# A change to a kernel

A Trainium2 kernel in raw Bass. Each change is traced through the code before it is run; then its result is given, and at the end why.

## The inputs

From the reference program:

~~~python
kernel_name = 'mk_seq_postln_d1_jaxref_r4_95c1f3'
~~~

The reference program's inputs, by name, type and shape:

~~~text
L0_attn_x: float32 [8, 1024, 256]
L0_attn_w_q: float32 [256, 256]
L0_attn_s_q: float32 []
L0_attn_b_q: float32 [256]
L0_attn_w_k: float32 [256, 256]
L0_attn_s_k: float32 []
L0_attn_b_k: float32 [256]
L0_attn_w_v: float32 [256, 256]
L0_attn_s_v: float32 []
L0_attn_b_v: float32 [256]
L0_attn_w_o: float32 [256, 256]
L0_attn_s_o: float32 []
L0_attn_b_o: float32 [256]
L0_ffn_w_gate: float32 [704, 256]
L0_ffn_w_up: float32 [704, 256]
L0_ffn_w_down: float32 [256, 704]
~~~

## The kernel

This version passes the check below. Parts that the changes do not touch are left out, as marked.

~~~python
import itertools
import math
from contextlib import ExitStack
from dataclasses import dataclass
from typing import Callable
import concourse.bass as bass
from concourse import mybir
F32 = mybir.dt.float32
F32R = mybir.dt.float32r
BF16 = mybir.dt.bfloat16
ALU = mybir.AluOpType
ACT = mybir.ActivationFunctionType
AX = mybir.AxisListType
P = 128
BANK = 512
NB, S, H = 8, 1024, 256
T = NB * S
NH, D = 16, 16
I = 704
BLK = 16
# ... lines 21 to 65 left out
class At:
    def __init__(self, r, k, unroll):
        self.r, self.k, self.u = r, k, unroll
    def plus(self, d):
        return At(self.r, self.k + d, self.u)
    def lin(self, a, c=0):
        return a * self.k + c if self.r is None else self.r * (a * self.u) + (a * self.k + c)
    def slot(self, n):
        return self.k % n
    def turn(self, n, a, c=0):
        if self.r is None:
            return a * (self.k // n) + c
        return self.r * (a * (self.u // n)) + (a * (self.k // n) + c)
    def ok(self, n):
        return self.r is not None or 0 <= self.k < n
# ... lines 81 to 89 left out
def wait(eng, sem, n):
    if isinstance(n, int):
        if n > 0:
            eng.wait_ge(sem, n)
    else:
        assert n.min_val > 0
        eng.wait_ge(sem, n)
# ... lines 97 to 110 left out
class MaximaOut:
    def __init__(self, turned_rows, mrow, turned, parted, arrived):
        self.turned_rows, self.mrow, self.turned, self.parted, self.arrived = turned_rows, mrow, turned, parted, arrived
    def turn(self, nc, dve, negmax, i):
        wait(dve, self.parted, i.lin(2))
        nc.vector.transpose(self.turned_rows[:, :], negmax[:, i.slot(RING)]).then_inc(self.turned, 1)
    def part(self, nc, pool, i):
        pool.wait_ge(self.turned, i.lin(1, 1))
        wait(pool, self.arrived, i.lin(ARRIVED))
        nc.gpsimd.tensor_copy(self.mrow[:, 0], self.turned_rows[:, :]).then_inc(self.parted, 1)
        pool.wait_ge(self.parted, i.lin(2, 1))
        nc.gpsimd.tensor_tensor(self.mrow[:, 1], self.turned_rows[:, :], self.mrow[:, 0].bitcast(F32),
                                ALU.subtract).then_inc(self.parted, 1)
# ... lines 124 to 131 left out
def build(nc, x, w_q, s_q, b_q, w_k, s_k, b_k, w_v, s_v, b_v, w_o, s_o, b_o, w_gate, w_up, w_down, out):
    x_tok = x.rearrange("b s h -> (b s) h")
    out_tok = out.rearrange("b s h -> (b s) h")
    qk_dram = nc.dram_tensor("qk_parts", [2, 2, NB, H, S], F32, kind="Internal").ap()
    ctx_dram = nc.dram_tensor("ctx_raw", [NG, P, T], F32, kind="Internal").ap()
    rden_dram = nc.dram_tensor("rden", [NH, T], F32, kind="Internal").ap()
    ready_dram = nc.dram_tensor("ready", [READY, P, 2 * HC * 2 * P], F32, kind="Internal").ap()
    with ExitStack() as ctx:
        sb = lambda name, shape, dt=F32: ctx.enter_context(nc.sbuf_tensor(name, shape, dt))
        sem = lambda name: ctx.enter_context(nc.semaphore(name))
        local = lambda inner: lambda name, shape, dt=F32: inner.enter_context(nc.sbuf_tensor(name, shape, dt))
        ps = ctx.enter_context(nc.psum_tensor("ps", [P, 8, BANK], F32))
# ... lines 144 to 148 left out
        amax_w = sb("amax_w", [P, 3, 8 * H // BLK])
        rcp_w = sb("rcp_w", [P, 3, 8 * H // BLK])
# ... lines 151 to 196 left out
        with ExitStack() as inner:
            second = attend(nc, local(inner), sem, room, qk_dram, vals, ctx_dram, rden_dram, ps, ident,
# ... lines 199 to 202 left out
        with nc.Block() as block:
            @block.sync
            def _(sp):
                first.sync(sp)
                second.sync(sp)
                third.sync(sp, range(TILES_RUN))
            @block.gpsimd
            def _(pool):
                first.gpsimd(pool)
                second.gpsimd(pool)
                third.gpsimd(pool, range(TILES_RUN))
            @block.tensor
            def _(pe):
                first.tensor(pe)
                second.tensor(pe)
                third.tensor(pe, range(FILL, TILES_RUN))
            @block.scalar
            def _(act):
                first.scalar(act)
                second.scalar(act)
                third.scalar(act, range(FILL, TILES_RUN))
            @block.vector
            def _(dve):
                first.vector(dve)
                second.vector(dve)
                third.vector(dve, range(FILL, TILES_RUN))
def project(nc, sb, sem, x_tok, ws, ss, bs, ffn_ws, amax_w, rcp_w, scales_done, qk_dram, vals, ps, ident, wT, s_all, b_col, b_row, numbers, weights_in,
# ... lines 230 to 290 left out
    def sync(sp):
# ... lines 292 to 308 left out
        def stage_weights(job):
            if job is None:
                return
            wait(sp, scales_done, 3 * job)
# ... lines 313 to 316 left out
        for i in chunks():
# ... lines 318 to 321 left out
            for m in range(4):
                sp.wait_ge(qk_split, i.lin(4, m + 1))
                half = qk_dram[m // 2].rearrange("t b (c p) n -> b c p t n", p=P)
                half = half[bass.ds(i.turn(2, 1), 1), m % 2, :, :, i.slot(2) * C:(i.slot(2) + 1) * C]
# ... lines 326 to 352 left out
    def tensor(pe):
# ... lines 354 to 362 left out
        def transpose_x(i):
            pe.wait_ge(x_in[i.slot(2)], i.turn(2, 16, 16))
            wait(pe, xT_ready, i.lin(1))
# ... lines 366 to 370 left out
        def max_unit(i, k):
# ... lines 372 to 377 left out
            wait(pe, max_read, u)
# ... lines 379 to 384 left out
        def queries_and_keys(i, m):
            wait(pe, qk_float, i.lin(4, m - 1))
# ... lines 387 to 395 left out
        def values(i, j):
            if j % 2 == 0:
                wait(pe, v_ready, i.lin(2, j // 2 - 1))
# ... lines 399 to 409 left out
        for i in chunks():
            if i.k == 1:
                weights_by_input(3)
            if 0 < i.k < NCH - 1:
                transpose_x(i.plus(1))
# ... lines 415 to 419 left out
            if i.k == 0:
                queries_and_keys(i, 1)
                transpose_x(i.plus(1))
# ... lines 423 to 441 left out
    def scalar(act):
        def copy_xT(i):
            act.wait_ge(xT_psum, i.lin(1, 1))
            if i.plus(2).ok(NCH):
                load_chunk(act, i.plus(2))
            wait(act, v_psum, i.lin(2, -2))
# ... lines 448 to 454 left out
        def copy_qk(i, m):
            act.wait_ge(qk_psum, i.lin(4, m + 1))
            wait(act, qk_split, i.lin(4, m - 1))
# ... lines 458 to 467 left out
        for i in chunks():
            if i.k == 1:
                copy_weights(3)
            if 0 < i.k < NCH - 1:
                copy_xT(i.plus(1))
            wait(act, qk_stored[i.slot(2)], i.turn(2, 64))
# ... lines 474 to 477 left out
            if i.k == 0:
                copy_xT(i.plus(1))
# ... lines 480 to 482 left out
    def vector(dve):
# ... lines 484 to 491 left out
        def whole_max(group, tiles, done):
            whole, first, second = (a.rearrange("p (h t) -> p h t", t=S // P)[:, :, 0:tiles]
                                    for a in (negmax[:, group], halfmax[:, group, 0], halfmax[:, group, 1]))
            dve.wait_ge(max_read, done)
            nc.vector.tensor_tensor(whole, first, second, ALU.min).then_inc(max_whole, 1)
        def split_x(i):
            dve.wait_ge(xT_ready, i.lin(1, 1))
            nc.vector.tensor_tensor(xl[:, i.slot(2)], xT[:, i.slot(2)], xh[:, i.slot(2)].bitcast(F32),
                                    ALU.subtract).then_inc(x_split, 1)
        def split_weights(m):
            dve.wait_ge(wT_ready, m + 1)
            nc.vector.tensor_tensor(wqk[:, 1, m], ps[:, w_bank(m), :].rearrange("p (c o) -> p c o", c=HC),
                                    wqk[:, 0, m].bitcast(F32), ALU.subtract).then_inc(w_split, 1)
        def split_qk(i, m):
            p = parts[:, i.slot(2), m]
            dve.wait_ge(qk_float, i.lin(4, m + 1))
            nc.vector.tensor_tensor(p[:, 1], qf[:, m % 2], p[:, 0].bitcast(F32),
                                    ALU.subtract).then_inc(qk_split, 1)
        def weight_scales(job):
            if job is None:
                return
            w = staged(job).rearrange("p (n e) -> p n e", e=BLK)
# ... lines 514 to 518 left out
            nc.vector.tensor_scalar(amax_w[0:np_, job, 0:nb], amax_w[0:np_, job, 0:nb], 1.0 / 6.0, 1e-12,
                                    ALU.mult, ALU.max).then_inc(scales_done, 1)
            dve.wait_ge(scales_done, 3 * job + 2)
            nc.vector.reciprocal(rcp_w[0:np_, job, 0:nb], amax_w[0:np_, job, 0:nb]).then_inc(scales_done, 1)
        def values(i, n):
            dve.wait_ge(v_psum, i.lin(2, n + 1))
            for j in (2 * n, 2 * n + 1):
                last = nc.vector.scalar_tensor_tensor(
# ... lines 527 to 529 left out
                    op0=ALU.mult, op1=ALU.add)
# ... lines 531 to 534 left out
        for i in chunks():
            if i.k == TURN:
                dve.wait_ge(max_whole, 1)
                maxima_out.turn(nc, dve, negmax, At(None, 0, RING))
            take_max(i, 0)
            if 0 < i.k < NCH - 1:
                split_x(i.plus(1))
# ... lines 542 to 544 left out
            if i.k == 0:
                split_x(i.plus(1))
# ... lines 547 to 558 left out
            weight_scales(scale_job(i.plus(-1)))
        whole_max(1, LEAD // GH, MU + LEAD)
    return Programs(sync, gpsimd, tensor, scalar, vector)
def ffn_weight_jobs(wgu, wd):
    np_ = wgu.shape[0]
    return [(wgu[:, 0].rearrange("p j (n e) -> p (j n) e", e=BLK), np_, 8 * H // BLK),
            (wgu[:, 1].rearrange("p j (n e) -> p (j n) e", e=BLK), np_, 8 * H // BLK),
            (wd[:, :, :].rearrange("p c (n e) -> p (c n) e", e=BLK), P, HC * I // BLK)]
# ... lines 567 to 576 left out
def load_raw(sp, p, x_tok, ctx_dram, rden_dram, dst, loaded):
# ... lines 578 to 580 left out
    for c in range(HC):
        sp.dma_start(dst[:, 0, c], raw[c, :, :, tokens]).then_inc(loaded, 16)
        sp.dma_start(dst[:, 2, c], rden[c, :, tokens].unsqueeze(1).to_broadcast([NH // HC, D, 2 * P])
# ... lines 584 to 602 left out
def attend(nc, sb, sem, room, qk_dram, vals, ctx_dram, rden_dram, ps, ident, ffn_ws, amax_w, rcp_w,
# ... lines 604 to 655 left out
    def maxima(i, s):
        if s < ST - AHEAD:
            return i.plus(1), 2 * (s + AHEAD)
        return i.plus(2), 2 * (s - (ST - AHEAD))
    def sync(sp):
        projections_done(sp)
        def store(i, qh):
# ... lines 663 to 666 left out
            if qh == 0:
                wait(sp, rden_stored, i.lin(16 * QH))
            sp.dma_start(sums[:, qh], craw[D:P:AV, qh, :].rearrange("h (s n) -> h s n", s=SB)
                         ).then_inc(craw_stored[qh], 16)
        def load_passing(p):
# ... lines 672 to 675 left out
            wait(sp, passing_stored, 16 * p)
# ... lines 677 to 681 left out
        for i in groups():
            if i.ok(NGR - 2):
                wait(sp, pv_done, i.lin(ST))
                load_stacks(sp, i.plus(2), qk_dram, qs, ks, stack_in)
# ... lines 686 to 689 left out
            if i.plus(-1).ok(NGR):
                store_rden(sp, i.plus(-1), rden_dram, sums, rden_ready, rden_stored)
            if i.plus(-NG - 1).ok(READY):
                store_passing(i.k - NG - 1)
            if i.ok(NGR):
                store(i, 0)
            if i.plus(-NG).ok(READY):
                load_passing(i.k - NG)
            if i.ok(NGR - 1):
                maxima_out.into_stack(sp, qs, i.plus(1))
# ... lines 700 to 703 left out
            if i.ok(NGR):
                store(i, 1)
    def tensor(pe):
        def max_due(i, u):
            if u == 0:
                pe.wait_ge(stack_in[i.slot(RING)], i.turn(RING, LOADS, LOADS))
            wait(pe, max_read, item[i.k, u] - 1)
# ... lines 711 to 717 left out
        def score_tile(i, s, n):
# ... lines 719 to 721 left out
            wait(pe, prob_ready, i.lin(ST * GH, scores_due(i, s, n)))
# ... lines 723 to 744 left out
        def values(i, s, half):
            qh, kt = divmod(s, KT)
            cols = slice(half * BANK // 2, (half + 1) * BANK // 2)
            if half == 0:
                pe.wait_ge(prob_ready, i.lin(ST * GH, (s + 1) * GH))
                if kt == 0:
                    wait(pe, craw_ready, i.lin(QH, qh))
# ... lines 752 to 760 left out
        def weights_across(n):
# ... lines 762 to 767 left out
            if piece == 0:
                wait(pe, wt_split, u)
# ... lines 770 to 775 left out
        for i in groups():
            for s in range(ST - 1 if i.k < 0 else 0, ST):
                ahead = (i.plus(1), 0) if s == ST - 1 else (i, s + 1)
                ahead = ahead if ahead[0].ok(NGR) else None
                j, u = maxima(i, s)
                j = j if j.ok(NGR) and i.k >= 0 else None
                max_and_scores(j, u, ahead, 0)
                before = (i, s - 1) if s else (i.plus(-1), ST - 1)
# ... lines 784 to 794 left out
                if before[0].ok(NGR):
                    values(*before, 0)
                max_and_scores(j, u + 1, ahead, 2)
                if before[0].ok(NGR):
# ... lines 799 to 801 left out
    def scalar(act):
        def exps(i, s, tiles):
            wait(act, pv_done, i.lin(ST, s - (PR - 1)))
# ... lines 805 to 809 left out
        def copy_values(i, qh):
            act.wait_ge(pv_done, i.lin(ST, (qh + 1) * KT))
            wait(act, craw_stored[qh], i.lin(32))
            nc.scalar.activation(craw[:, qh], ps[:, PV, :], ACT.Copy).then_inc(craw_ready, 1)
        for i in groups():
            for s in range(ST):
                j, t = (i.plus(1), 0) if s == ST - 1 else (i, s + 1)
                before, qh = (i, s // KT - 1) if s else (i.plus(-1), QH - 1)
                if j.ok(NGR):
                    exps(j, t, range(0, GH - 1))
                if s % KT == 0 and before.ok(NGR):
                    copy_values(before, qh)
                if j.ok(NGR):
# ... lines 823 to 829 left out
    def vector(dve):
        def weights_across(u):
# ... lines 832 to 838 left out
            nc.vector.tensor_tensor(low, across, high.bitcast(F32), ALU.subtract).then_inc(wt_split, 1)
        for i in groups():
            if i.k < 0:
                continue
            for s in range(ST):
# ... lines 844 to 846 left out
                if s == 4 and i.plus(-1).ok(NGR):
                    invert_sums(nc, dve, i.plus(-1), sums, craw_stored, rden_ready)
                j, first = maxima(i, s)
                for u in (first, first + 1):
                    if j.ok(NGR):
# ... lines 852 to 856 left out
                    if s == ST - AHEAD and u == 0 and i.ok(NGR - 1):
                        dve.wait_ge(max_read, item[i.k + 1, MU - 1] + 1)
                        maxima_out.turn(nc, dve, negmax, i.plus(1))
        fill.vector(dve, range(FILL))
    def gpsimd(pool):
# ... lines 862 to 869 left out
        def pass_pair(p):
            pool.wait_ge(passing_in, 80 * (p + 1))
            nc.gpsimd.tensor_tensor(passing[:, 0], passing[:, 0], passing[:, 2],
                                    ALU.mult).then_inc(passing_ready, 1)
# ... lines 874 to 879 left out
            if 0 <= group[0] - 2 - NG < READY:
                pass_pair(group[0] - 2 - NG)
        next_maxima()
        projections_done(pool)
        pool.wait_ge(scales_done, 9)
        for job in range(3):
            pool.wait_ge(ffn_w_in[job], 16)
        for job, half in itertools.product(range(3), range(2)):
            w, np_, nb = ffn_weight_jobs(wgu, wd)[job]
            nb = nb // 2
            blocks = slice(half * nb, (half + 1) * nb)
            w = w[:, blocks]
            norm, mag, tmp = (f[0:np_, 0:nb * BLK].rearrange("p (n e) -> p n e", e=BLK) for f in fq)
            rcp = rcp_w[0:np_, job, blocks].unsqueeze(2).to_broadcast([np_, nb, BLK])
            scale = amax_w[0:np_, job, blocks].unsqueeze(2).to_broadcast([np_, nb, BLK])
            link(nc.gpsimd.tensor_tensor(norm, w, rcp, ALU.mult))
            link(nc.gpsimd.tensor_scalar(w, norm, 0.0, 2.0, ALU.is_gt, ALU.mult))
            link(nc.gpsimd.tensor_tensor(norm, norm, norm, ALU.mult))
            for m, (mid, gain) in enumerate(MIDS):
                dst = mag if m == 0 else tmp
                link(nc.gpsimd.tensor_scalar(dst, norm, mid * mid, gain, ALU.is_gt, ALU.mult))
                if m:
                    link(nc.gpsimd.tensor_tensor(mag, mag, tmp, ALU.add))
            link(nc.gpsimd.tensor_tensor(w, w, mag, ALU.mult))
            link(nc.gpsimd.tensor_tensor(w, w, mag, ALU.subtract))
            link(nc.gpsimd.tensor_tensor(w, w, scale, ALU.mult))
        assert n[0] == FQ_STEPS
        while group[0] < NGR:
            next_maxima()
    return Programs(sync, gpsimd, tensor, scalar, vector)
def feed_buffers(sb):
    IC = (I + P - 1) // P
    NBX, NBH = H // BLK, I // BLK
    stats = sb("stats", [P, 2, 6])
    mv = sb("mv", [P, 3, 2])
    rstd = sb("rstd", [P, 3, 2])
    centre = sb("centre", [P, 2, 2])
    bend_of_x = sb("bend_of_x", [P, H])
    bend_of_h = sb("bend_of_h", [P, I])
    xm = sb("xm", [P, H], BF16)
    xqT = sb("xqT", [P, 2, HC, P], F32R)
    blocks = sb("blocks", [P, 2, 3, NBH + NBX])
    hm = sb("hm", [P, 2, I], BF16)
    hg = sb("hg", [P, I])
    hq = sb("hq", [P, I])
    hT = sb("hT", [P, IC, P])
    fin = sb("fin", [P, 2, H])
    return stats, mv, rstd, centre, bend_of_x, bend_of_h, xm, xqT, blocks, hm, hg, hq, hT, fin
def feed(nc, sem, room, first_room, buffers, x_tok, ctx_dram, rden_dram, out_tok, ps, ident, wT, s_all, b_row, wguT, wd, wdT,
         wt_psum, wt_ready, wt_split, numbers, sums, craw_ready, craw_stored, rden_ready, rden_stored,
         ready_dram, pairs, pair_in, passing_stored):
    NT = T // P
    IC = (I + P - 1) // P
    DN, WO, HT, GU = (0, 7), 1, 2, 4
    U = 7
    NBX, NBH = H // BLK, I // BLK
    RDEN_IN, RDEN_OUT = 6, 8
    RAW = 2 * READY
    def takes(room):
        taken = [0]
        def take(*shape):
            at = taken[0]
            taken[0] = at + math.prod(shape)
            part = room[:, at:taken[0]]
            return part if len(shape) == 1 else part.rearrange("p (a b) -> p a b", a=shape[0])
        return take
    take = takes(first_room)
    (stats, mv, rstd, centre, bend_of_x, bend_of_h, xm, xqT, blocks, hm, hg, hq, hT, fin) = buffers
    hs, xs = blocks[:, :, :, 0:NBH], blocks[:, :, :, NBH:NBH + NBX]
    grids = [0]
    y = take(H)
    x1 = take(U, H)
    xn = take(H)
    xg = take(H)
    xq = take(H)
    take = takes(room)
    sg = take(I)
    h = take(I)
    hn = take(2, I)
    z = take(2, H)
# ... lines 960 to 966 stand in the diff
    x_across = ps[:, HT + 1, H:2 * H]
    def due(eng, name, n):
        wait(eng, sems[name], min(n, NT) if isinstance(n, int) else n)
    def each(ks):
        return (At(None, k, U) for k in ks)
    def sync(sp, ks):
        def load(t):
            p = t.k // 2
            due(sp, "wo_used", t.lin(1, 2 - 2 * PAIRS))
            if p < READY:
                if p == PAIRS:
                    sp.wait_ge(passing_stored, 16 * (READY - 1))
                if p == READY - 1:
                    sp.wait_ge(passing_stored, 16 * READY)
                load_ready(sp, p, ready_dram, pairs, pair_in)
            else:
                if p == READY:
                    for qh in range(QH):
                        sp.wait_ge(craw_stored[qh], 32 * NGR)
                    sp.wait_ge(rden_stored, 16 * QH * NGR)
                load_raw(sp, p, x_tok, ctx_dram, rden_dram, pairs[:, p % PAIRS], pair_in[p % PAIRS])
        for i in each(ks):
            if i.k == RDEN_OUT:
                store_rden(sp, At(None, NGR - 1, U), rden_dram, sums, rden_ready, rden_stored)
            t = i.plus(2 * (PAIRS - 1))
            if i.k % 2 == 0 and i.k > 0 and t.ok(NT):
# ... lines 993 to 999 stand in the diff
            sp.wait_ge(stored[j], 16 * (NT // 2))
    def part_of(t, c):
        return slice(0, P) if c < IC - 1 else slice(t.slot(2) * HALF, (t.slot(2) + 1) * HALF)
    def across(t, c):
        if c < IC - 1:
            return slice(0, P), slice(c * P, (c + 1) * P)
        return slice(0, part_of(t, c).stop), slice(I - part_of(t, c).stop, I)
    def tensor(pe, ks, cs=range(HC)):
        def output_projection(t):
            pair, half = t.k // 2, t.k % 2
            if 0 in cs:
                if t.k < RAW:
                    pe.wait_ge(pair_in[pair % PAIRS], pair_loads(pair))
                else:
                    pe.wait_ge(sems["ctx_ready"], t.k - RAW + 1)
                due(pe, "wo_used", t.lin(1))
            for c in cs:
                last = nc.tensor.matmul(ps[:, WO, 0:H], pairs[:, pair % PAIRS, 0, c, half * P:(half + 1) * P], wT[:, 1, c, :],
                                        start=c == 0, stop=c == HC - 1)
            if HC - 1 in cs:
                last.then_inc(sems["wo_psum"], 1)
        def gate_and_up(t):
            due(pe, "xqT_ready", t.lin(1, 1))
            due(pe, "h_made", t.lin(1))
            for n0 in range(0, 2 * I, BANK):
                n1 = min(n0 + BANK, 2 * I)
                for n, (a, b) in enumerate(PRODUCTS):
                    for c in range(HC):
                        last = nc.tensor.matmul(ps[:, GU + n0 // BANK, 0:n1 - n0], xqT[:, a, c, :],
                                                wguT[:, b, c, n0:n1], start=n == 0 and c == 0,
                                                stop=n == len(PRODUCTS) - 1 and c == HC - 1)
                if n0 < I <= n1:
                    last.then_inc(sems["gate_psum"], 1)
            last.then_inc(sems["up_psum"], 1)
        def h_by_width(t):
            due(pe, "hq_ready", t.lin(1, 1))
            for c in (4, 5, 0, 1, 2, 3):
                rows, columns = across(t, c)
                last = nc.tensor.transpose(ps[rows, HT + c // 4, (c % 4) * P:(c % 4 + 1) * P],
                                           hq[:, columns], ident[:, :])
                if c in (3, IC - 1):
                    last.then_inc(sems["hT_psum"], 1)
        def wd_across(n):
            pe.wait_ge(wt_ready, 2 * HC + n)
            for c in (2 * n, 2 * n + 1):
                for tile in range(1 if c < IC - 1 else 2):
                    rows, columns = across(At(None, tile, U), c)
                    if tile == 1:
                        pe.wait_ge(craw_ready, QH * NGR)
                    for o in range(HC):
                        last = nc.tensor.transpose(
                            ps[rows, DN[tile], (c % 2) * H + o * P:(c % 2) * H + (o + 1) * P],
                            wd[:, o, columns], ident[:, :])
            last.then_inc(wt_psum, 1)
        def down(t):
            due(pe, "z_used", t.lin(1, -1))
            if t.k == 0:
                pe.wait_ge(wt_ready, 2 * HC + IC // 2)
            for c in (4, 0, 1, 2, 3):
                if c in (4, 0):
                    pe.wait_ge(sems["hT_ready"], t.lin(2, 1 if c == 4 else 2))
# ... lines 1061 to 1069 stand in the diff
        def x1_by_width(t):
            due(pe, "xq_ready", t.lin(1, 1))
            due(pe, "xqT_ready", t.lin(1))
            wait(pe, sems["hT_ready"], min(t.lin(2, 1 - 2 * 3), 2 * NT))
            for c in range(HC):
                last = nc.tensor.transpose(x_across[:, c * P:(c + 1) * P], xq[:, c * P:(c + 1) * P],
                                           ident[:, :])
            last.then_inc(sems["xt_psum"], 1)
        for i in each(ks):
            if i.k == FILL:
                pe.wait_ge(wt_split, 2 * HC)
            for lag, stage in ((1, output_projection), (3, x1_by_width), (6, down), (3, gate_and_up), (5, h_by_width)):
                if lag == 6 and 0 <= i.k - FILL < IC // 2:
                    wd_across(i.k - FILL)
                if i.plus(-lag).ok(NT):
                    stage(i.plus(-lag))
    def scalar(act, ks, lags=range(10)):
        def shift(t, n, at, chain):
            link = Chain(act, sems[chain], 2, t)
            link(nc.scalar.activation(centre[:, n, 0:1], mv[:, at, 0:1], ACT.Copy, scale=-1.0))
# ... lines 1090 to 1095 stand in the diff
            nc.scalar.activation(fin[:, t.slot(2)], z[:, t.slot(2)], ACT.Identity, bias=centre[:, 1, 1:2],
                                 scale=rstd[:, second(t), 1:2]).then_inc(sems["fin_ready"], 1)
        def x1_normal(t):
            due(act, "rstd1_ready", t.lin(1, 1))
            shift(t, 0, 0, "shift1_chain")
            due(act, "z_used", t.lin(1, 1 - U))
            nc.scalar.activation(x1[:, t.slot(U)], y[:, :], ACT.Identity, bias=centre[:, 0, 1:2],
                                 scale=rstd[:, 0, 1:2]).then_inc(sems["x1_ready"], 1)
        def silu(t):
            due(act, "gate_psum", t.lin(1, 1))
            due(act, "h_made", t.lin(1))
            gate = ps[:, GU:GU + 3, :].rearrange("p b n -> p (b n)")[:, 0:I]
            nc.scalar.activation(sg[:, :], gate, ACT.Silu).then_inc(sems["silu_ready"], 1)
        def copy_hT(t):
            act.wait_ge(sems["hT_psum"], t.lin(2, 1))
            due(act, "dn_read", t.lin(1))
            if t.slot(2) == 0:
                due(act, "dn_psum", t.lin(1))
            rows = part_of(t, IC - 1)
            nc.scalar.activation(hT[:, 4, :], ps[:, HT + 1, 0:P], ACT.Copy)
            nc.scalar.activation(hT[rows, 5, :], ps[rows, HT + 1, P:2 * P],
                                 ACT.Copy).then_inc(sems["hT_ready"], 1)
            act.wait_ge(sems["hT_psum"], t.lin(2, 2))
            nc.scalar.activation(hT[:, 0:4, :].rearrange("p c n -> p (c n)"), ps[:, HT, :],
                                 ACT.Copy).then_inc(sems["hT_ready"], 1)
        def bend_x(t):
            due(act, "xn_ready", t.lin(1, 1))
            nc.scalar.activation(bend_of_x[:, :], xn[:, :], ACT.Square,
                                 scale=BEND).then_inc(sems["xbend_ready"], 1)
            due(act, "xbend_ready", t.lin(1, 1))
            due(act, "xgrid_ready", t.lin(1))
            nc.scalar.activation(xm[:, :], bend_of_x[:, :], ACT.Identity,
                                 bias=numbers[:, 3:4]).then_inc(sems["xm_ready"], 1)
        def bend_h(t):
            n = t.slot(2)
            due(act, "hn_ready", t.lin(1, 1))
            nc.scalar.activation(bend_of_h[:, :], hn[:, n], ACT.Square,
                                 scale=BEND).then_inc(sems["hbend_ready"], 1)
            due(act, "hbend_ready", t.lin(1, 1))
            due(act, "hgrid_ready", t.lin(1, -1))
            nc.scalar.activation(hm[:, n], bend_of_h[:, :], ACT.Identity,
                                 bias=numbers[:, 3:4]).then_inc(sems["hm_ready"], 1)
        def copy_wd(n):
            act.wait_ge(wt_psum, 2 * HC + n + 1)
            whole = min(2, IC - 1 - 2 * n)
            last = nc.scalar.activation(wdT[:, 2 * n:2 * n + whole, :],
                                        ps[:, DN[0], 0:whole * H].rearrange("p (c o) -> p c o", o=H), ACT.Copy)
            for tile in range(0 if whole == 2 else 2):
                rows = part_of(At(None, tile, U), IC - 1)
                last = nc.scalar.activation(wdT[rows, IC - 1, :], ps[rows, DN[tile], H:2 * H], ACT.Copy)
            last.then_inc(wt_ready, 1)
        def copy_xqT(t):
            due(act, "xt_psum", t.lin(1, 1))
            due(act, "up_psum", t.lin(1))
            nc.scalar.activation(xqT[:, 0].rearrange("p c n -> p (c n)"), x_across,
                                 ACT.Copy).then_inc(sems["xqT_high"], 1)
        for i in each(ks):
            for lag, stage in ((3, copy_xqT), (9, output), (2, bend_x), (4, bend_h), (3, silu), (1, x1_normal),
                               (5, copy_hT)):
                if lag in lags and i.plus(-lag).ok(NT):
                    stage(i.plus(-lag))
                if lag == 3 and stage is copy_xqT and 0 <= i.k - FILL < IC // 2:
                    copy_wd(i.k - FILL)
    def vector(dve, ks):
        by = lambda a: a.rearrange("p (n e) -> p n e", e=BLK)
        def link(ins):
            grids[0] += 1
            ins.then_inc(sems["grid_chain"], 1)
        def scale(top, scales):
            dve.wait_ge(sems["grid_chain"], grids[0])
            link(nc.vector.scalar_tensor_tensor(out=scales, in0=top, scalar=1.0 / 6.0,
                                                in1=numbers[:, 2:3].to_broadcast([P, top.shape[1]]), op0=ALU.mult,
                                                op1=ALU.max))
        def invert(scales, inverse):
            dve.wait_ge(sems["grid_chain"], grids[0])
            link(nc.vector.reciprocal(inverse, scales))
        class Grid:
            def __init__(self, t, src, blocks, norm, magic):
                self.t, self.src, self.blocks, self.norm, self.magic = t, src, blocks, norm, magic
            def top(self):
                link(nc.vector.tensor_reduce(self.blocks[:, 0], by(self.src), AX.X, ALU.max,
                                             apply_absolute_value=True))
            def divide(self):
                dve.wait_ge(sems["grid_chain"], grids[0])
                n = self.blocks.shape[2]
                return nc.vector.scalar_tensor_tensor(
                    out=by(self.norm), in0=by(self.src), scalar=NUDGE,
                    in1=self.blocks[:, 2].unsqueeze(2).to_broadcast([P, n, BLK]), op0=ALU.mult,
                    op1=ALU.mult)
            def add(self, bent):
                due(dve, bent, self.t.lin(1, 1))
                return nc.vector.tensor_tensor(self.norm, self.norm, self.magic, ALU.add)
        for i in each(ks):
            if i.k == RDEN_IN:
                invert_sums(nc, dve, At(None, NGR - 1, U), sums, craw_stored, rden_ready)
            t1, t2, t3, t4, t7 = (i.plus(-lag) for lag in (1, 2, 3, 4, 7))
            on1, on2, on3, on4, on7 = (t.ok(NT) for t in (t1, t2, t3, t4, t7))
            gx = Grid(t2, x1[:, t2.slot(U)], xs[:, t2.slot(2)], xn[:, :], xm[:, :])
            n4 = t4.slot(2)
            gh = Grid(t4, h[:, :], hs[:, n4], hn[:, n4], hm[:, n4])
            if on4:
                due(dve, "h_made", t4.lin(1, 1))
                due(dve, "hq_ready", t4.lin(1, -1))
                gh.top()
            if on2:
                due(dve, "x1_ready", t2.lin(1, 1))
                due(dve, "xq_ready", t2.lin(1, -1))
                gx.top()
            if on1:
                due(dve, "wo_psum", t1.lin(1, 1))
                pair, half = t1.k // 2, t1.k % 2
                if t1.k < RAW:
                    dve.wait_ge(pair_in[pair % PAIRS], pair_loads(pair))
                else:
                    dve.wait_ge(sems["xb_ready"], t1.k - RAW + 1)
                due(dve, "x1_ready", t1.lin(1))
                nc.vector.scalar_tensor_tensor(out=y[:, :], in0=ps[:, WO, 0:H], scalar=s_all[:, 3:4],
                                               in1=pairs[:, pair % PAIRS, 1, half], op0=ALU.mult,
                                               op1=ALU.add).then_inc(sems["wo_used"], 1)
            if on3:
                due(dve, "xqT_high", t3.lin(1, 1))
                nc.vector.tensor_tensor(xqT[:, 1].rearrange("p c n -> p (c n)"), x_across,
                                        xqT[:, 0].rearrange("p c n -> p (c n)").bitcast(F32),
                                        ALU.subtract).then_inc(sems["xqT_ready"], 1)
            if on2 or on4:
                which = slice(0 if on4 else NBH, NBH + NBX if on2 else NBH)
                tops, scales, inverses = (blocks[:, i.slot(2), n, which] for n in range(3))
                scale(tops, scales)
                invert(scales, inverses)
            if on2:
                gx.divide().then_inc(sems["xn_ready"], 1)
            if on4:
                gh.divide().then_inc(sems["hn_ready"], 1)
            if on1:
                due(dve, "wo_used", t1.lin(1, 1))
                nc.vector.bn_stats(stats[:, 0], y[:, :]).then_inc(sems["stats1_ready"], 1)
                due(dve, "stats1_ready", t1.lin(1, 1))
                due(dve, "rstd1_ready", t1.lin(1))
                nc.vector.bn_aggr(mv[:, 0], stats[:, 0]).then_inc(sems["mv1_ready"], 1)
            if on2:
                gx.add("xm_ready").then_inc(sems["xsum_ready"], 1)
                due(dve, "xsum_ready", t2.lin(1, 1))
                due(dve, "xq_ready", t2.lin(1))
                nc.vector.tensor_tensor(xg[:, :], xn[:, :], xm[:, :],
                                        ALU.subtract).then_inc(sems["xgrid_ready"], 1)
            if on7:
                due(dve, "dn_psum", t7.lin(1, 1))
                due(dve, "fin_ready", t7.lin(1, -1))
                nc.vector.tensor_tensor(z[:, t7.slot(2)], ps[:, DN[t7.slot(2)], 0:H], x1[:, t7.slot(U)],
                                        ALU.add).then_inc(sems["z_used"], 1)
                due(dve, "z_used", t7.lin(1, 1))
# ... lines 1247 to 1252 stand in the diff
                up = ps[:, GU:GU + 3, :].rearrange("p b n -> p (b n)")[:, I:2 * I]
                nc.vector.tensor_tensor(h[:, :], sg[:, :], up, ALU.mult).then_inc(sems["h_made"], 1)
            if on7:
# ... lines 1256 to 1261 stand in the diff
            link(nc.gpsimd.tensor_tensor(rstd[:, n, 0:1], mv[:, n, 1:2], numbers[:, 0:1], ALU.add))
            nc.gpsimd.tensor_tensor(rstd[:, n, 1:2], rstd[:, n, 0:1], numbers[:, 1:2],
                                    ALU.pow).then_inc(sems[name], 1)
            link.close()
        for i in each(ks):
            if RAW <= i.k < NT:
                pair, half = i.k // 2, i.k % 2
                pool.wait_ge(pair_in[pair % PAIRS], pair_loads(pair))
                raw, rcp = (pairs[:, pair % PAIRS, part, :, half * P:(half + 1) * P] for part in (0, 2))
                nc.gpsimd.tensor_tensor(raw, raw, rcp, ALU.mult).then_inc(sems["ctx_ready"], 1)
                with_b = pairs[:, pair % PAIRS, 1, half]
                nc.gpsimd.tensor_tensor(with_b, with_b, b_row[:, 1], ALU.add).then_inc(sems["xb_ready"], 1)
            t = i.plus(-1)
            if t.ok(NT):
                due(pool, "mv1_ready", t.lin(1, 1))
                due(pool, "x1_ready", t.lin(1))
                power(t, 0, "pow1_chain", "rstd1_ready")
            t = i.plus(-2)
            if t.ok(NT):
                due(pool, "xgrid_ready", t.lin(1, 1))
                due(pool, "xt_psum", t.lin(1))
                nc.gpsimd.tensor_tensor(xq[:, :].rearrange("p (n e) -> p n e", e=BLK),
                                        xg[:, :].rearrange("p (n e) -> p n e", e=BLK),
# ... lines 1285 to 1291 stand in the diff
                due(pool, "hgrid_ready", t.lin(1, 1))
                wait(pool, sems["hT_psum"], t.lin(2))
                nc.gpsimd.tensor_tensor(hq[:, :].rearrange("p (n e) -> p n e", e=BLK),
                                        hg[:, :].rearrange("p (n e) -> p n e", e=BLK),
                                        hs[:, t.slot(2), 1].unsqueeze(2).to_broadcast([P, NBH, BLK]),
                                        ALU.mult).then_inc(sems["hq_ready"], 1)
            t = i.plus(-7)
            if t.ok(NT):
                due(pool, "mv2_ready", t.lin(1, 1))
                due(pool, "fin_ready", t.lin(1, -1))
                power(t, second(t), "pow2_chain", "rstd2_ready")
    return Programs(sync, gpsimd, tensor, scalar, vector)
_INS = ["x", "w_q", "s_q", "b_q", "w_k", "s_k", "b_k", "w_v", "s_v", "b_v", "w_o", "s_o", "b_o"]
def kernel(**inputs):
    import numpy as _np
    import concourse.bacc as _bacc
    from concourse import mybir as _mybir
    from concourse.bass_utils import run_bass_kernel_spmd as _run
    names = ["L0_attn_" + n for n in _INS] + ["L0_ffn_w_gate", "L0_ffn_w_up", "L0_ffn_w_down"]
    nc = _bacc.Bacc("TRN2", target_bir_lowering=False, num_devices=1)
    arrays, args = {}, []
    for name in names:
        a = _np.ascontiguousarray(inputs[name])
        if a.ndim == 0:
            a = a.reshape(1)
        arrays[f"in_{name}_dram"] = a
        args.append(nc.dram_tensor(f"in_{name}_dram", a.shape, _mybir.dt.from_np(a.dtype), kind="ExternalInput").ap())
    args.append(nc.dram_tensor("out_0_dram", (NB, S, H), F32, kind="ExternalOutput").ap())
    build(nc, *args)
    r = _run(nc, [arrays], core_ids=[0])
    return r.results[0]["out_0_dram"]
~~~

## The check

Each version is built for the chip and then run in the instruction-level simulator with its race detector on. The run must end, and the outputs must be finite and agree with the reference within bounds. A version can fail by a data race, a semaphore race, a deadlock, NaN or inf, wrong values, a read of memory that it has not written, or a refusal by the build. The simulator fills memory that was never written with NaN and refuses most reads of bytes that still belong to an earlier tile. The race detector takes semaphore waits and drains, with what follows from them, as order. Queue order serves between TensorE's matmuls and transposes, except in the row-tile case below; on another engine it does not order a compute instruction's write after an earlier compute instruction's read, whatever the distance. It also counts as data races, when nothing orders them, two engines on one PSUM bank and 32-partition quadrant, reads included; two matmuls from different row tiles of one tiling mode into one bank and quadrant; and two Pool instructions in which different Q7 cores both read or both write the same 16 partitions, the cores being counted from each operand's start partition. A wait on an engine's compute instruction covers its earlier compute instructions. Most reads of SBUF or PSUM bytes last written under another tensor's name are refused, padding included.

## Change 1, to the kernel above

~~~diff
--- before.py
+++ after.py
@@ -960,7 +960,7 @@
     names = ("xb_ready ctx_ready wo_psum wo_used mv1_ready rstd1_ready "
              "x1_ready xsum_ready xgrid_ready xq_ready xt_psum xqT_high xqT_ready xn_ready xm_ready xbend_ready hn_ready hm_ready hbend_ready gate_psum up_psum silu_ready h_made "
              "hsum_ready hgrid_ready hq_ready hT_psum hT_ready dn_read dn_psum z_used mv2_ready rstd2_ready fin_ready "
-             "stats1_ready stats2_ready grid_chain pow1_chain pow2_chain shift1_chain shift2_chain").split()
+             "stats1_ready stats2_ready grid_chain pow1_chain pow2_chain shift1_chain shift2_chain last_ready").split()
     sems = {name: sem(name) for name in names}
     stored = [sem(f"stored{j}") for j in range(2)]
     second = lambda t: 1 + t.slot(2)
@@ -993,7 +993,10 @@
                 load(t)
             t = i.plus(-9)
             if t.ok(NT):
-                due(sp, "fin_ready", t.lin(1, 1))
+                if t.k < NT - 1:
+                    due(sp, "fin_ready", t.lin(1, 1))
+                else:
+                    sp.wait_ge(sems["last_ready"], 1)
                 sp.dma_start(out_tok[bass.ds(t.lin(P), P), :], fin[:, t.slot(2)]
                              ).then_inc(stored[t.slot(2)], 16)
         for j in range(2):
@@ -1061,9 +1064,9 @@
                 last = nc.tensor.matmul(ps[:, DN[t.slot(2)], 0:H], hT[:, c, :], wdT[:, c, :],
                                         start=c == 4, stop=False)
             last.then_inc(sems["dn_read"], 1)
-            if t.slot(2) == 0:
+            if t.slot(2) == 0 and t.k < NT - 2:
                 return
-            for tile in (t.plus(-1), t):
+            for tile in (t.plus(-1), t) if t.k < NT - 2 else (t,):
                 rows = part_of(tile, IC - 1)
                 nc.tensor.matmul(ps[:, DN[tile.slot(2)], 0:H], hT[rows, IC - 1, :], wdT[rows, IC - 1, :],
                                  start=False, stop=True).then_inc(sems["dn_psum"], 1)
@@ -1090,6 +1093,8 @@
             link(nc.scalar.activation(centre[:, n, 1:2], centre[:, n, 0:1], ACT.Copy, scale=rstd[:, at, 1:2]))
             link.close()
         def output(t):
+            if t.k == NT - 1:
+                return
             due(act, "rstd2_ready", t.lin(1, 1))
             shift(t, 1, second(t), "shift2_chain")
             wait(act, stored[t.slot(2)], t.turn(2, 16))
@@ -1247,6 +1252,14 @@
                 nc.vector.bn_stats(stats[:, 1], z[:, t7.slot(2)]).then_inc(sems["stats2_ready"], 1)
             if on4:
                 gh.add("hm_ready").then_inc(sems["hsum_ready"], 1)
+            if t4.k == NT - 1:
+                due(dve, "hsum_ready", t4.lin(1, 1))
+                due(dve, "hq_ready", t4.lin(1))
+                nc.vector.tensor_tensor(hg[:, :], hn[:, n4], hm[:, n4], ALU.subtract).then_inc(sems["hgrid_ready"], 1)
+                due(dve, "hgrid_ready", t4.lin(1, 1))
+                wait(dve, sems["hT_psum"], t4.lin(2))
+                nc.vector.tensor_tensor(by(hq[:, :]), by(hg[:, :]), hs[:, n4, 1].unsqueeze(2).to_broadcast([P, NBH, BLK]),
+                                        ALU.mult).then_inc(sems["hq_ready"], 1)
             if on3:
                 due(dve, "silu_ready", t3.lin(1, 1))
                 due(dve, "up_psum", t3.lin(1, 1))
@@ -1256,6 +1269,11 @@
                 due(dve, "stats2_ready", t7.lin(1, 1))
                 due(dve, "fin_ready", t7.lin(1, -1))
                 nc.vector.bn_aggr(mv[:, second(t7)], stats[:, 1]).then_inc(sems["mv2_ready"], 1)
+            if t7.k == NT - 1:
+                due(dve, "rstd2_ready", t7.lin(1, 1))
+                wait(dve, stored[t7.slot(2)], t7.turn(2, 16))
+                nc.vector.tensor_scalar(fin[:, t7.slot(2)], z[:, t7.slot(2)], mv[:, second(t7), 0:1],
+                                        rstd[:, second(t7), 1:2], ALU.subtract, ALU.mult).then_inc(sems["last_ready"], 1)
     def gpsimd(pool, ks):
         def power(t, n, chain, name):
             link = Chain(pool, sems[chain], 1, t)
@@ -1285,7 +1303,7 @@
                                         xs[:, t.slot(2), 1].unsqueeze(2).to_broadcast([P, NBX, BLK]),
                                         ALU.mult).then_inc(sems["xq_ready"], 1)
             t = i.plus(-4)
-            if t.ok(NT):
+            if t.ok(NT - 1):
                 due(pool, "hsum_ready", t.lin(1, 1))
                 nc.gpsimd.tensor_tensor(hg[:, :], hn[:, t.slot(2)], hm[:, t.slot(2)],
                                         ALU.subtract).then_inc(sems["hgrid_ready"], 1)
~~~

### Trace

1. Hunks in the diff's order, with NT = 8192/128 = 64.
 - `names`: adds one semaphore, `last_ready`.
 - `sync`: tile 63 waits on `last_ready` >= 1 in place of `fin_ready` >= 64.
 - `down`: tiles 62 and 63 each close their own group in banks `DN[0]` = 0 and `DN[1]` = 7; semaphores `dn_read`, `dn_psum`.
 - `output`: returns at once for tile 63, so `shift2_chain`, `centre`, `fin` and `fin_ready` lose that turn.
 - `vector`, first block: makes `hg` and `hq` of tile 63 and increments `hgrid_ready` and `hq_ready`.
 - `vector`, second block: writes `fin[:, 1]` of tile 63 from `z`, `mv`, `rstd`.
 - `gpsimd`: `t.ok(NT - 1)` drops tile 63 from the lag-4 stage.

2. `down` counts. Tile 0 returns, tile 1 closes tiles 0 and 1 (`dn_psum` = 2). Middle: tile 30 returns, 31 closes both (32). Tile 60 returns (60 < 62); tile 61 closes 60 and 61 (62). At tile 62 `t.k < NT - 2` is 62 < 62, false, so there is no return and the tuple is `(t,)`: `dn_psum` = 63. Tile 63 brings 64. The total is unchanged, one per tile in tile order.

3. Are the half-chunk operands of tile 62 ready one tile earlier than before? `copy_hT` increments `hT_ready` with the chunk-5 copy, and `down(62)` waits for 2*62+1 = 125 at c = 4 and 126 at c = 0. `hT[0:64, 5]` is therefore written; `wdT` is long complete. The group starts with `start=c == 4`, writes all 128 output partitions, and the half matmul adds with `start=False`. The two half matmuls use rows 0:64 into bank 0 and rows 64:128 into bank 7, never the same bank. Bank 0 sees only the lower row tile, as with tile 60.

4. Bank reuse. `down(62)` waits `z_used` >= 61, so the read of bank 0 for tile 60 is over. `down(63)` waits for 62, so bank 7 of tile 61 is read. DVE reads bank 0 for tile 62 after `dn_psum` >= 63, when PE has only bank 7 and the transpose banks left. No bank is shared at one time.

5. Can `copy_hT(63)` overwrite what the half matmul of tile 62 still reads? It waits `dn_read` >= 63, raised by the last full matmul, before the half one. It writes chunks 0 to 4 and `hT[64:128, 5]`; the half matmul reads `hT[0:64, 5]`. The bytes are disjoint. The half matmul of tile 61 did read rows 64:128, but it precedes the full matmuls of 62 on PE, and the `dn_read` wait covers it. `copy_hT(62)` waits `dn_psum` >= 62, reachable from `down(61)`.

6. New `hg` write, DVE at i = 67 with t4 = 63, n4 = 1. It reads `hn[:, 1]` after `hsum_ready` >= 64, its own add just above, and `hm`, which that add already waited for through `hm_ready`. The old reader of `hg` is Pool's product for tile 62, ended by `hq_ready` >= `t4.lin(1)` = 63. That also orders Pool's earlier write of `hg`.

7. New `hq` write. RAW on `hg`: `hgrid_ready` >= 64. WAR against PE: `hT_psum` >= `t4.lin(2)` = 126 means both transpose groups of tile 62 are done. WAW with Pool: `hq_ready` 63, already met. The scales are `hs[:, 1, 1]`; at i = 67 `i.slot(2)` = 1, so the row matches, and `invert` waited on `grid_chain` after `scale` wrote it. Nothing overwrites that row later: at i = 69 both `on2` and `on4` are false.

8. Two engines now increment `hgrid_ready` and `hq_ready`. Could a wait be met by the wrong one? Pool's 63rd `hgrid_ready` is met before its 63rd `hq_ready` is raised, and DVE waits for the latter before raising 64. Pool's 63rd `hq_ready` precedes DVE's 64th by the same wait. `bend_h(63)` waits `hgrid_ready` for 62, and the transpose of tile 62 waits `hq_ready` for 63; later increments follow in order.

9. Does DVE's new wait at i = 67 form a cycle? It needs `h_by_width(62)`, PE at i = 67, after `down(61)`. That needs `z_used` 60 (DVE i = 66) and `hT_ready` 124 (ACT i = 66). `hq_ready` 63 comes from Pool at i = 66, which waits `hsum_ready` 63 (DVE i = 66) and `hT_psum` 124 (PE i = 66). `hm_ready` 64 comes from ACT at i = 67, where `output(58)` needs Pool's `rstd2_ready` 59 from i = 65 and `bend_h(63)` needs `hn_ready` 64, raised earlier in DVE's same trip. None needs a DVE instruction after the wait.

10. Then PE's `h_by_width(63)` at i = 68 needs `hq_ready` 64 from DVE i = 67. `down(62)`, ahead of it on PE, waits `hT_ready` 126, so banks 2 and 3 are copied out before they are rewritten.

11. `fin` of tile 63, DVE i = 70. `mv[:, 2]` comes from `bn_aggr`, `mv2_ready` 64; Pool waits for it before `rstd2_ready` 64, which DVE awaits, so both pointer scalars have landed. `z[:, 1]` was covered by `z_used` 64. Value: (z - mean) * rstd equals the former z*rstd + (-mean*rstd) up to rounding. Both scalars are fp32 `[P, 1]`, so they have the same dtype, as the Trainium skill's VectorE page requires of a pair; output and tensor input are SBUF F32, and the argument order matches the `amax_w` call.

12. `fin[:, 1]` reuse: `stored[1]` >= 16*31 = 496 is all 31 odd stores, tiles 1 to 61; the 32nd cannot be issued before `last_ready`. ACT's write for tile 61 precedes its store. `output(62)` writes slot 0. On a cycle: SP's tile 61 store needs `fin_ready` 62, ACT at i = 70, which needs `rstd2_ready` 62 only. Pool's power for tile 63 needs `fin_ready` 62 likewise.

13. Waits left on `fin_ready` after the loss of the 64th: SP tile 62 asks 63; DVE and Pool at tile 63 ask 62. The final `stored` waits still total 32 stores each. ACT's chain of tile 63 has no later user.

14. The complete semaphore count and `Chain` are in lines left out; one more semaphore is small against the 256 on the core, of which some are reserved, though the total cannot be formed.

15. Weighing: no printed line leaves an unordered access, a missing increment or a wrong operand. The riskiest new access is the DVE overwrite of `hq` for tile 63, closed by `wait(dve, sems["hT_psum"], t4.lin(2))` with the `hq_ready` wait above it. The forecast is a pass, with the unseen semaphore total as the remaining doubt.

Verdict before the run: it passes the check (chance of passing: 88 in 100).

### Result

The version passed the check. It also gave the right result on a Trainium2 chip.

## Why change 1 passed

A near version failed with a semaphore race:

~~~text
SemaphoreRace: DVE (I-32408) increments semaphore 187:fin_ready from 63 to 64 and is not ordered after SP (I-1731)'s wait for it >= 63, which can be met by Activation (I-27108) (incremented it to 63) and also by this update: on hardware the wait may pass after either.
~~~

From that version to this one:

~~~diff
--- before.py
+++ after.py
@@ -961,5 +961,5 @@
              "x1_ready xsum_ready xgrid_ready xq_ready xt_psum xqT_high xqT_ready xn_ready xm_ready xbend_ready hn_ready hm_ready hbend_ready gate_psum up_psum silu_ready h_made "
              "hsum_ready hgrid_ready hq_ready hT_psum hT_ready dn_read dn_psum z_used mv2_ready rstd2_ready fin_ready "
-             "stats1_ready stats2_ready grid_chain pow1_chain pow2_chain shift1_chain shift2_chain").split()
+             "stats1_ready stats2_ready grid_chain pow1_chain pow2_chain shift1_chain shift2_chain last_ready").split()
     sems = {name: sem(name) for name in names}
     stored = [sem(f"stored{j}") for j in range(2)]
@@ -994,5 +994,8 @@
             t = i.plus(-9)
             if t.ok(NT):
-                due(sp, "fin_ready", t.lin(1, 1))
+                if t.k < NT - 1:
+                    due(sp, "fin_ready", t.lin(1, 1))
+                else:
+                    sp.wait_ge(sems["last_ready"], 1)
                 sp.dma_start(out_tok[bass.ds(t.lin(P), P), :], fin[:, t.slot(2)]
                              ).then_inc(stored[t.slot(2)], 16)
@@ -1271,5 +1274,5 @@
                 wait(dve, stored[t7.slot(2)], t7.turn(2, 16))
                 nc.vector.tensor_scalar(fin[:, t7.slot(2)], z[:, t7.slot(2)], mv[:, second(t7), 0:1],
-                                        rstd[:, second(t7), 1:2], ALU.subtract, ALU.mult).then_inc(sems["fin_ready"], 1)
+                                        rstd[:, second(t7), 1:2], ALU.subtract, ALU.mult).then_inc(sems["last_ready"], 1)
     def gpsimd(pool, ks):
         def power(t, n, chain, name):
~~~

The easiest place to break was the moved last output. In the printed code DVE makes `fin` of tile 63 at i = 70, while ACT makes tile 62 in `output` at i = 71. DVE's waits are `rstd2_ready` >= 64, `stored[1]` >= 496 and `fin_ready` >= 62. None orders DVE after ACT's 63rd `fin_ready` increment or after SP's wait for tile 62.

In the near version DVE's `tensor_scalar` ended in `.then_inc(sems["fin_ready"], 1)`. Its increment could bring `fin_ready` to 63 before ACT's did, and SP could then store `fin[:, 0]` before ACT wrote tile 62 there. The message names this: DVE (I-32408) is not ordered after SP (I-1731)'s wait >= 63, which Activation (I-27108) or DVE can meet. The early store itself was not run.

Here `.then_inc(sems["last_ready"], 1)` and `sp.wait_ge(sems["last_ready"], 1)` give tile 63 its own semaphore. `fin_ready` has ACT as sole incrementer and ends at 63. The deciding rule: an increment that could meet a wait meant for another must be ordered after that wait or after the increments that the wait counts.

`hgrid_ready` and `hq_ready` do keep two incrementing engines. There DVE waits `hq_ready` >= 63 before its `hgrid_ready` increment and `hT_psum` >= 126 before its `hq_ready` increment.

The trace in hindsight. The forecast was right. Step 8 decided most of it: it asked whether a second incrementing engine could meet another's wait. Steps 12 and 13 recount the `fin_ready` and `stored` waits correctly (63, 62, 496), but no step says why `last_ready` must be apart from `fin_ready`, the very fault of the near version.

Step 12 is false in "which needs `rstd2_ready` 62 only": `output(61)` also waits `stored[1]` >= 16*30 = 480 and its `shift2_chain` links. The store of tile 59 is earlier work and the links are `output(61)`'s own instructions, so no cycle follows.

Step 14 rested on left-out lines; the pass settles its doubt about the semaphore total.

To carry over. When the last turn of a stage moves to another engine, check for each semaphore it increments whether that increment can arrive before the old engine's previous one and meet a wait meant for it; either the moved increment is ordered after that wait or after the increments that it counts, or the moved turn needs its own semaphore.
